# A change to a kernel

A Trainium2 kernel in raw Bass. Each change is traced through the code before it is run; then its result is given, and at the end why.

## The inputs

The reference program's inputs, by name, type and shape:

~~~text
x: float32 [12500, 256]
src: int32 [212500]
dst: int32 [212500]
edge_weight: float32 [212500]
L0_ffn_gamma: float32 [256]
L0_ffn_beta: float32 [256]
L0_ffn_Wr: float32 [256, 8]
L0_ffn_br: float32 [8]
L0_ffn_W1: float32 [8, 256, 512]
L0_ffn_b1: float32 [8, 512]
L0_ffn_W2: float32 [8, 512, 256]
L0_ffn_b2: float32 [8, 256]
~~~

## The kernel

This version passes the check below. Parts that the changes do not touch are left out, as marked.

~~~python
import numpy as np
import concourse.bass as bass
from concourse import mybir
from contextlib import ExitStack
F32 = mybir.dt.float32
F32R = mybir.dt.float32r
BF16 = mybir.dt.bfloat16
I32 = mybir.dt.int32
U32 = mybir.dt.uint32
ALU = mybir.AluOpType
ACT = mybir.ActivationFunctionType
AX = mybir.AxisListType
P = 128
N, D = 12500, 256
NEDGE = 212500
E, H = 8, 512
EPS = 1e-5
KD, KH = D // P, H // P
EROWS, ECOLS = 125, NEDGE // 125
EBLK = -(-ECOLS // P)
# ... lines 21 to 23 left out
ROW0 = 9
PICK = 8
ROUNDS = -(-EBLK * EROWS // PICK)
G = 7
TILES = -(-N // P)
GROUPS = TILES // G
PARTS = ((0, 4), (4, G))
PAIRS = [(s, min(s + 2, G)) for s in range(0, G, 2)]
NP = len(PAIRS)
LAST = N - (TILES - 1) * P
PAIR = 2 * P
NPAIR = (2 * N - E) // PAIR + E
CAP = (TILES + 2) * P
SPARE = 2
TABLE = NPAIR + 7
SLOTS = E * CAP + SPARE * P
META = 4
ROW = D + META
OUT_ROWS = N + PAIR
PIECES = E * KD
EARLY = 8
W2B = 2
BESIDE = GROUPS - 2
LATE = [(2, n) for n in range(BESIDE, PIECES)] + [(1, n) for n in range(EARLY, PIECES)]
LB = 5
ZB = 2
MB = 4
YB = 4
UN = 4
RZ = 3
TAIL = UN + NPAIR % UN
def wait_from(engine, sem, value):
    if not isinstance(value, int) or value > 0:
# ... lines 57 to 67 stand in the diff
PLACE_STEPS = 10
def experts(nc, engine, tile_expert, i):
    _, numbers = nc.values_load_multi_w_load_instructions(
        tile_expert[0:1, bass.ds(UN * i, 8)], engines=(engine.engine,), min_val=0, max_val=E - 1,
        skip_runtime_bounds_check_because="the table is cut off at the last expert")
    return numbers
class Steps:
    def __init__(self, engine, sem, start):
        self.engine, self.sem, self.start, self.n = engine, sem, start, 0
    def did(self, ins):
        ins.then_inc(self.sem, 1)
        self.n += 1
    def wait(self, apart=None):
        self.engine.wait_ge(self.sem, self.start + self.n)
        if apart is not None:
            self.engine.sem_inc(apart, 1)
    def then(self, ins):
        self.did(ins)
        self.wait()
def build(nc, x, src, dst, edge_weight, gamma, beta, Wr, br, W1, b1, W2, b2, out):
    ctx = ExitStack()
    with ctx:
        def sb(name, shape, dt):
            return ctx.enter_context(nc.sbuf_tensor(name, shape, dt))
        def sem(name):
            return ctx.enter_context(nc.semaphore(name))
        slots = nc.dram_tensor("slots", [SLOTS, ROW], F32, kind="Internal").ap()
# ... lines 95 to 100 left out
        onesb = sb("onesb", [P, P], BF16)
        before = sb("before", [P, P], BF16)
        iota_d = sb("iota_d", [P, D], F32)
# ... lines 104 to 128 left out
        wanted = sb("wanted", [P, PICK], U32)
# ... lines 130 to 135 left out
        n_max = sb("n_max", [1, 1], I32)
        bn6 = sb("bn6", [P, 2, G, 6], F32)
        mv = sb("mv", [P, 2, G, 2], F32)
        var_u = sb("var_u", [P, 2, G], F32)
# ... lines 140 to 163 stand in the diff
        tiles_f = sb("tiles_f", [P, E], F32)
        ends = sb("ends", [P, E], F32)
        jump = sb("jump", [P, E], F32)
# ... lines 167 to 174 stand in the diff
        wadd = sb("wadd", [P, 2], F32)
        b1T = sb("b1T", [P, E * KH], F32)
# ... lines 177 to 203 stand in the diff
        key_raw = raw[0]
# ... lines 205 to 217 stand in the diff
        zin = [sb(f"zin{i}", [P, 2, ROW], F32) for i in range(ZB)]
        xh = [sb(f"xh{i}", [P, KD * PAIR], F32R) for i in range(2)]
        xl = [sb(f"xl{i}", [P, KD * PAIR], F32R) for i in range(2)]
# ... lines 221 to 228 stand in the diff
        dve_passed = sem("dve_passed")
        pool_passed = sem("pool_passed")
        raw_in = [sem(f"raw_in{h}") for h in range(2)]
        small_in = sem("small_in")
# ... lines 233 to 253 left out
        stage2_in = [sem(f"stage2_in{i}") for i in range(W2B)]
        w2_high = sem("w2_high")
        w2_low = sem("w2_low")
        late_in = [sem(f"late_in{i}") for i in range(LB)]
# ... lines 258 to 266 left out
        x_in = [[sem(f"x_in{i}_{h}") for h in range(2)] for i in range(2)]
        x1_out = [sem(f"x1_out{h}") for h in range(2)]
# ... lines 269 to 282 left out
        place_step = sem("place_step")
        gap_ready = sem("gap_ready")
        egap_ready = sem("egap_ready")
        chosen_ready = sem("chosen_ready")
# ... lines 287 to 297 stand in the diff
        xh_ready = sem("xh_ready")
        xl_ready = sem("xl_ready")
        meta_step = sem("meta_step")
        yid_ready = sem("yid_ready")
        meta_ready = sem("meta_ready")
# ... lines 303 to 310 left out
        y_ready = sem("y_ready")
        y_out = [[sem(f"y_out{i}_{n}") for n in range(2)] for i in range(YB)]
        x_tiled = x[0:(TILES - 1) * P, :].rearrange("(n p) d -> p n d", p=P)
        out_tiled = out[0:(TILES - 1) * P, :].rearrange("(n p) d -> p n d", p=P)
        def load_edges(engine, a, i):
            rows = a.rearrange("(p c) -> p c", p=EROWS)
            for h, (left, right) in enumerate(EHALF):
                for lo, hi in EPARTS:
                    engine.dma_start(raw[i].bitcast(a.dtype)[lo:hi, left:right], rows[lo:hi, left:right]).then_inc(raw_in[h], 16)
        block = ctx.enter_context(nc.Block())
        @block.sync
        def _(sp):
# ... lines 323 to 328 left out
            def load_x(g, b, h, full=True):
                lo, hi = PARTS[h]
                if full or h == 0:
                    sp.dma_start(xg[b][:, lo:hi, :], x_tiled[:, bass.ds(g * G + lo, hi - lo), :]).then_inc(x_in[b][h], 16)
                else:
                    sp.dma_start(xg[b][:, lo:hi - 1, :], x_tiled[:, g * G + lo:g * G + hi - 1, :]).then_inc(x_in[b][h], 16)
                    sp.dma_start(xg[b][0:LAST, G - 1, :], x[(TILES - 1) * P:N, :]).then_inc(x_in[b][h], 16)
# ... lines 336 to 353 left out
            def load_late(m):
                b, (w, n) = m % LB, LATE[m]
                if m < W2B:
                    sp.wait_ge(w2_low, BESIDE - W2B + m + 1)
                elif m < LB:
                    sp.wait_ge(xT_mm, NP * GROUPS)
                else:
                    sp.wait_ge(late_low, m - LB + 1)
                    if LATE[m - LB][0] == 1:
                        sp.wait_ge(late_read, m - LB - (PIECES - BESIDE) + 1)
                if w == 2:
                    sp.dma_start(late[b].rearrange("p (k d) -> p k d", k=2), piece2(n)).then_inc(late_in[b], 16)
                else:
                    sp.dma_start(late[b], piece1(n)).then_inc(late_in[b], 16)
# ... lines 368 to 371 left out
            sp.wait_ge(block_turned, EBLK)
# ... lines 373 to 383 left out
            turn_over(GROUPS - 3, 1, full=False)
            load_w2(GROUPS - 4)
            turn_over(GROUPS - 2, 0, load=False)
            load_w2(GROUPS - 3)
            for m in range(LB):
                load_late(m)
            lo, hi = PARTS[1]
            sp.wait_ge(g_added, NP * GROUPS)
            sp.dma_start(out_tiled[:, (GROUPS - 1) * G:(GROUPS - 1) * G + lo, :], x1g[:, 0:lo, :]).then_inc(x1_out[0], 16)
            sp.dma_start(out_tiled[:, (GROUPS - 1) * G + lo:TILES - 1, :], x1g[:, lo:G - 1, :]).then_inc(x1_out[1], 16)
# ... lines 394 to 404 stand in the diff
                for h in range(2):
# ... lines 406 to 444 stand in the diff
            pool.wait_ge(s_const, 3)
            pool.affine_select(out=ident[:, :], in_=ident[:, :], compare_op=ALU.not_equal, fill=1.0,
                               base=0, pattern=[[-1, P]], channel_multiplier=1)
            pool.affine_select(out=before[:, :], in_=before[:, :], compare_op=ALU.is_gt, fill=0.0,
                               base=0, pattern=[[1, P]], channel_multiplier=-1)
            pool.memset(ones[:, :], 1.0)
            pool.iota(first_no[:, :], pattern=[[0, 1]], base=1 - ROW0 * ECOLS, channel_multiplier=1, allow_small_or_imprecise_dtypes=True)
# ... lines 452 to 461 left out
            pool.iota(tok[:, :], pattern=[[P, G]], base=0, channel_multiplier=1, allow_small_or_imprecise_dtypes=True).then_inc(s_const, 1)
            def low1(n):
                e, k = n // KD, n % KD
                wait_apart(pool, w1_high, n + 1, pool_passed)
                pool.tensor_tensor(w1l[:, e, k, :], stage[n], w1h[:, e, k, :].bitcast(F32), ALU.subtract).then_inc(w1_low, 1)
            def fetch(r):
                wait_apart(pool, wanted_ready, r + 1, pool_passed)
                for j in range(PICK):
                    pool.indirect_dma_start(pw[:, j:j + 1], None, edge_weight.rearrange("(n a) -> n a", a=1),
                                            bass.IndirectOffsetOnAxis(ap=wanted[:, j:j + 1], axis=0)).then_inc(weights_in, 16)
            fetch(0)
            pool.wait_ge(n_max_ready, 1)
            most = pool.value_load(n_max[0:1, 0:1], min_val=0, max_val=ECT)
            with pool.If(most > PICK):
                with pool.Fori(1, ROUNDS) as r:
# ... lines 477 to 482 stand in the diff
                wait_apart(pool, routed, g + 1, pool_passed)
                for s in range(G):
# ... lines 485 to 493 stand in the diff
                for c in range(YB):
                    if c != u and (c < u or not isinstance(i, int) or i > 0):
                        for n in range(2):
                            wait_apart(pool, y_out[c][n], 16 * (i if c < u else i - 1) + apart, pool_passed)
                wait_apart(pool, yid_ready, j + 1, pool_passed)
                for n in range(2):
                    wait_apart(pool, y_ready, 2 * j + n + 1, pool_passed)
                    pool.indirect_dma_start(out[:, :], bass.IndirectOffsetOnAxis(ap=yid[u % MB][:, n:n + 1], axis=0),
                                            ysb[u % YB][:, n, :], None, compute_op=ALU.add).then_inc(y_out[u % YB][n], 16)
            for h in range(2):
                pool.wait_ge(x1_out[h], 16 * (GROUPS + h))
            pool.wait_ge(filled, 16 * (E + 2))
# ... lines 506 to 509 left out
            with pool.Fori(2, NPAIR // UN) as i:
                for u in range(UN):
                    scatter_add(i, u)
            for u in range(NPAIR % UN):
                scatter_add(NPAIR // UN, u)
# ... lines 515 to 520 stand in the diff
                return bank[b][:, 0:n]
            pe.wait_ge(s_const, 4)
            for i in range(EBLK):
                if i % 7 == 0:
                    pe.wait_ge(keys_ready, i // 7 + 1)
                m = P if i < EBLK - 1 else ELAST
                nc.tensor.transpose(bank[i // 4][0:m, (i % 4) * P:(i % 4) * P + EROWS],
                                    key_raw[:, i * P:i * P + m], ident[0:EROWS, 0:EROWS]).then_inc(block_turned, 1)
            pe.wait_ge(block_out, 4)
            pe.wait_ge(wrg_ready, 1)
            for k in range(KD):
                last = nc.tensor.matmul(bank[6][:, 0:E], betb[:, k, :], wr[:, k, :], start=(k == 0), stop=(k == KD - 1))
            last.then_inc(lbias_mm, 1)
            def bias_columns(out_, w_, n):
                e, k = n // KD, n % KD
                for hb in range(KH):
                    at = E * KH * k + KH * e + hb
                    last = nc.tensor.matmul(out_[:, at:at + 1], w_[:, hb * P:(hb + 1) * P], bet[:, k:k + 1], start=True, stop=True)
                return last
            def bias(lo, hi):
                for n in range(lo, hi):
                    pe.wait_ge(stage_in[n], 16)
                    bias_columns(bank[7][:, 64:], stage[n], n).then_inc(w1_read, 1)
            def late_bias(lo, hi):
                for m in range(lo, hi):
                    if LATE[m][0] == 1:
                        pe.wait_ge(late_in[m % LB], 16 * (m // LB) + 16)
                        bias_columns(bank[6][:, 64:], late[m % LB], LATE[m][1]).then_inc(late_read, 1)
            bias(0, BIAS_FIRST)
            def pick_rows(r):
# ... lines 551 to 553 left out
                for q in range(2):
                    last = nc.tensor.matmul(bank[q], ones[:, :], diag_key[:, 4 * q:4 * q + 4, :].rearrange("p j n -> p (j n)"), start=True, stop=True)
                last.then_inc(rows_ready, 1)
            def product(turn_no, column):
                for j in range(PICK):
                    pe.wait_ge(hot_ready, PICK * turn_no + j + 1)
                    for m in range(KD):
                        last = nc.tensor.matmul(bank[4 + m][:, column:column + D], hot_s[j % 2][:, m * P:(m + 1) * P], hot_d[j % 2],
# ... lines 562 to 577 left out
            def turn(pair, source, target):
                for a, s in enumerate(range(*pair)):
                    for k in range(KD):
                        last = nc.tensor.transpose(target[:, a * D + k * P:a * D + (k + 1) * P], source[:, s, k * P:(k + 1) * P], ident[:, :])
                return last
            def turn_x(g, q):
# ... lines 584 to 586 left out
                turn(PAIRS[q], xn, bank[q % 2]).then_inc(xT_mm, 1)
            def edge_product(g, q):
                pe.wait_ge(xT_ready, NP * g + q + 1)
                wait_from(pe, g_added, used(g, q))
                for a in range(PAIRS[q][1] - PAIRS[q][0]):
                    for k in range(KD):
                        last = nc.tensor.matmul(bank[2 + q % 2][:, a * D:(a + 1) * D], xT[q % 2][:, a * D + k * P:a * D + (k + 1) * P], table[:, k, :],
                                                start=(k == 0), stop=(k == KD - 1))
                last.then_inc(g_ready, 1)
            def turn_z(g, q, b):
                pe.wait_ge(z_ready, G * g + PAIRS[q][1])
                turn(PAIRS[q], zg[b], bank[4 + q % 2]).then_inc(zT_mm, 1)
            def logits(g, q):
                pe.wait_ge(zT_ready, NP * g + q + 1)
                for a, s in enumerate(range(*PAIRS[q])):
                    for k in range(KD):
                        last = nc.tensor.matmul(bank[6][:, s * E:(s + 1) * E], zT[q % 2][:, a * D + k * P:a * D + (k + 1) * P], wrg[:, k, :],
                                                start=(k == 0), stop=(k == KD - 1))
                last.then_inc(logits_ready, 1)
# ... lines 606 to 611 left out
            def group(g, b, x_side=True, z_side=True, older=True):
# ... lines 613 to 617 left out
                    turn_x(g, 3)
                if older:
                    ranks(g - 2)
# ... lines 621 to 634 stand in the diff
            group(0, 0, z_side=False, older=False)
            group(1, 1, older=False)
            for g in range(2, GROUPS):
                group(g, g % 2)
            group(GROUPS, 0, x_side=False)
# ... lines 640 to 646 stand in the diff
            pe.wait_ge(w2_low, BESIDE)
            pe.wait_ge(late_low, len(LATE))
            def turn_pair(i, u):
                j, b = UN * i + u, u % 2
                pe.wait_ge(z_in[u % ZB], 16 * (UN // ZB) * i + 16 * (u // ZB) + 16)
                wait_from(pe, xl_ready, j - 1)
                for k in range(KD):
                    for n in range(2):
                        last = nc.tensor.transpose(bank[b][:, k * PAIR + n * P:k * PAIR + (n + 1) * P], zin[u % ZB][:, n, k * P:(k + 1) * P], ident[:, :])
                last.then_inc(zx_mm, 1)
            def up(i, u):
# ... lines 658 to 660 left out
                for q in range(2):
                    wait_from(pe, h_ready, 2 * (j - 2) + q + 1 if isinstance(i, int) else 2 * j + q - 3)
                    for m in range(2):
                        hb = 2 * q + m
                        for k in range(KD):
                            for w, xs in ((0, xh), (1, xh), (0, xl)):
                                last = nc.tensor.matmul(bank[2 + 2 * b + q][:, m * PAIR:(m + 1) * PAIR], w1s[b][:, w, k, hb * P:(hb + 1) * P],
                                                        xs[b][:, k * PAIR:(k + 1) * PAIR], start=(k == 0 and w == 0 and xs is xh),
                                                        stop=(k == KD - 1 and xs is xl))
                    last.then_inc(h_mm, 1)
# ... lines 671 to 709 left out
        def _(dve):
# ... lines 711 to 725 left out
            for k in range(KD):
                v.tensor_scalar(wrg[:, k, :], wr[:, k, :], gam[:, k:k + 1], None, ALU.mult)
                last = v.tensor_scalar(betb[:, k, :], ones[:, :], bet[:, k:k + 1], None, ALU.mult)
# ... lines 729 to 795 left out
            def pick_round(r, start, spare=None, second=None):
                first = spare is not None
# ... lines 798 to 885 left out
            def route(g, b, full=True):
                t = Steps(dve, route_step, ROUTE_STEPS * g)
                dve.wait_ge(logits_ready, NP * g + NP)
                t.did(v.tensor_tensor(lg[:, :, :], bank[6][:, 0:G * E].rearrange("p (s e) -> p s e", s=G), over_tiles(lbias[:, :]), ALU.add))
                yield
                for k, l in ((0, lg), (1, lg2)):
                    t.wait()
                    t.did(v.tensor_reduce(best[:, k, :], l[:, :, :], AX.X, ALU.max))
                    yield
                    t.wait()
                    t.did(v.tensor_tensor(tmp8[:, :, :], l[:, :, :], over_experts(best[:, k, :]), ALU.is_equal))
                    yield
                    t.wait()
                    t.did(v.tensor_tensor(tmp8[:, :, :], tmp8[:, :, :], over_tiles(first_e[:, :]), ALU.mult))
                    yield
                    t.wait()
                    t.did(v.tensor_reduce(which[:, k, :], tmp8[:, :, :], AX.X, ALU.max))
                    yield
                    t.wait()
                    t.did(v.tensor_tensor(oh[:, k, :, :], over_tiles(first_e[:, :]), over_experts(which[:, k, :]), ALU.is_equal))
                    yield
                    if k == 0:
                        t.wait()
                        t.did(v.scalar_tensor_tensor(out=lg2[:, :, :], in0=oh[:, 0, :, :], scalar=-3.0e38, in1=lg[:, :, :], op0=ALU.mult, op1=ALU.add))
                        yield
                v.tensor_tensor(gap[:, :], best[:, 1, :], best[:, 0, :], ALU.subtract).then_inc(gap_ready, 1)
                t.wait()
                by_tile = chosen[:, :, 1:G + 1].rearrange("p e s -> p s e")
                t.did(v.tensor_tensor(by_tile, oh[:, 0, :, :], oh[:, 1, :, :], ALU.add))
                if not full:
                    t.did(v.tensor_scalar(rowok[:, :], rowok[:, :], float(LAST), None, ALU.is_lt))
                    t.wait()
                    t.did(v.tensor_scalar(chosen[:, :, G], chosen[:, :, G], rowok[:, :], None, ALU.mult))
                yield
                t.wait(apart=dve_passed)
                v.tensor_tensor_scan(out=earlier[:, :, :].rearrange("p e s -> p (e s)"), data0=running[:, :, :].rearrange("p e s -> p (e s)"),
                                     data1=chosen[:, :, :].rearrange("p e s -> p (e s)"), initial=0.0, op0=ALU.mult, op1=ALU.add).then_inc(chosen_ready, 1)
                yield
                t.did(v.tensor_copy(zg[b][:, :, D], tok[:, :]))
                t.did(v.tensor_scalar(zg[b][:, :, D + 1], which[:, 0, :], -1.0, float(E), ALU.mult, ALU.add))
                t.wait()
                t.did(v.tensor_scalar(tok[:, :], tok[:, :], float(G * P), None, ALU.add))
                assert t.n == ROUTE_STEPS or not full, t.n
                yield
            def place(g, b):
                t = Steps(dve, place_step, PLACE_STEPS * g)
                dve.wait_ge(rank_ready, g + 1)
                t.did(v.tensor_tensor(rank[:, :, :], bank[7][:, 0:G * E].rearrange("p (e s) -> p s e", e=E), over_tiles(base_e[:, :]), ALU.add))
                t.did(v.tensor_copy(chosen[:, :, 0], earlier[:, :, G]))
                dve.wait_ge(egap_ready, g + 1)
                t.did(v.tensor_scalar(esum[:, :], egap[:, :], 1.0, None, ALU.add))
                yield
                t.wait()
                t.did(v.reciprocal(wtop[:, :], esum[:, :]))
                t.did(v.tensor_tensor(tmp8b[:, :, :], oh[:, 0, :, :], rank[:, :, :], ALU.mult))
                yield
                t.wait()
                t.did(v.tensor_copy(zg[b][:, :, D + 2], wtop[:, :]))
                t.did(v.tensor_tensor(wsec[:, :], egap[:, :], wtop[:, :], ALU.mult))
                with nc.allow_low_precision(reason="summed in float32, whole numbers below 2^24"):
                    t.did(v.tensor_reduce(pos[b][:, 0, :], tmp8b[:, :, :], AX.X, ALU.add))
                yield
                t.wait()
                t.did(v.tensor_tensor(zg[b][:, :, D + 3], wsec[:, :], wtop[:, :], ALU.subtract))
                t.did(v.tensor_tensor(tmp8b[:, :, :], oh[:, 1, :, :], rank[:, :, :], ALU.mult))
                yield
                t.wait()
                with nc.allow_low_precision(reason="summed in float32, whole numbers below 2^24"):
                    v.tensor_reduce(pos[b][:, 1, :], tmp8b[:, :, :], AX.X, ALU.add).then_inc(routed, 1)
                assert t.n == PLACE_STEPS, t.n
            def low_late(m):
                (w, n), a = LATE[m], late[m % LB]
                e, k = n // KD, n % KD
                dve.wait_ge(late_high, m + 1)
                if w == 2:
                    v.tensor_tensor(w2l[:, e, 2 * k:2 * k + 2, :], a.rearrange("p (k d) -> p k d", k=2),
                                    w2h[:, e, 2 * k:2 * k + 2, :].bitcast(F32), ALU.subtract).then_inc(late_low, 1)
                else:
                    v.scalar_tensor_tensor(out=w1l[:, e, k, :], in0=a, scalar=gam[:, k:k + 1], in1=w1h[:, e, k, :].bitcast(F32),
                                           op0=ALU.mult, op1=ALU.subtract).then_inc(late_low, 1)
# ... lines 966 to 973 stand in the diff
                    for _ in range(4):
                        fill(scales)
                for _ in places:
                    fill(scales)
                def add(q):
                    lo, hi = PAIRS[q]
                    if not first:
                        for h, part in enumerate(PARTS):
                            if lo == part[0]:
                                dve.wait_ge(x1_out[h], 16 * g)
                        dve.wait_ge(z_ready, G * (g - 1) + hi)
                    dve.wait_ge(g_ready, NP * g + q + 1)
                    v.tensor_tensor(x1g[:, lo:hi, :], bank[2 + q % 2][:, 0:(hi - lo) * D].rearrange("p (s d) -> p s d", d=D),
                                    xg[b][:, lo:hi, :], ALU.add).then_inc(g_added, 1)
# ... lines 988 to 1001 left out
                t.wait(apart=dve_passed)
# ... lines 1003 to 1006 left out
                t.wait()
# ... lines 1008 to 1013 left out
                t.wait()
# ... lines 1015 to 1017 left out
                for _ in router:
# ... lines 1019 to 1022 left out
                if g == GROUPS - 1:
                    low2(g - 2)
            group(0, 0, first=True)
            group(1, 1)
            for g in range(2, GROUPS - 2):
# ... lines 1028 to 1043 stand in the diff
            t.then(v.tensor_scalar(tiles_i[:, :], cnt_i[:, :], 8, None, ALU.arith_shift_right))
            t.then(v.tensor_copy(tiles_f[:, :], tiles_i[:, :]))
            t.did(v.tensor_tensor_scan(out=ends[:, :], data0=ones[:, 0:E], data1=tiles_f[:, :], initial=0.0, op0=ALU.mult, op1=ALU.add))
            t.did(v.tensor_scalar(jump[:, :], tiles_f[:, :], float(-PAIR), float(CAP), ALU.mult, ALU.add))
            t.then(v.tensor_scalar(tile_row[:, :], iota_d[:, 0:TABLE], float(PAIR), None, ALU.mult))
            for e in range(E):
                t.did(v.scalar_tensor_tensor(out=tile_e[:, :], in0=iota_d[:, 0:TABLE], scalar=ends[:, e:e + 1], in1=tile_e[:, :], op0=ALU.is_ge, op1=ALU.add))
                t.then(v.tensor_scalar(tmp_t[:, :], iota_d[:, 0:TABLE], ends[:, e:e + 1], jump[:, e:e + 1], ALU.is_ge, ALU.mult))
                t.then(v.tensor_tensor(tile_row[:, :], tile_row[:, :], tmp_t[:, :], ALU.add))
            v.tensor_scalar(tile_i[:, 0, :], tile_e[0:1, :], float(E - 1), None, ALU.min)
            v.tensor_scalar(tile_i[:, 1, :], tile_row[0:1, :], float(E * CAP), None, ALU.min).then_inc(tables_ready, 1)
            t = Steps(dve, turn_step, 0)
# ... lines 1056 to 1061 stand in the diff
                dve.wait_ge(z_in[b], 16 * (UN // ZB) * i + 16 * (u // ZB) + 16)
                wait_from(dve, y_ready, 2 * (j - MB + 1))
                wait_from(dve, meta_ready, j)
                v.scalar_tensor_tensor(out=wadd[:, :], in0=z[:, :, D + 1], scalar=tile_e[:, bass.ds(j, 1)], in1=z[:, :, D + 3],
                                       op0=ALU.not_equal, op1=ALU.mult).then_inc(meta_step, 1)
                v.tensor_copy(yrow[r][:, :], z[:, :, D]).then_inc(meta_step, 1)
                dve.wait_ge(meta_step, 2 * j + 2)
                v.tensor_tensor(ywt[r][:, :], wadd[:, :], z[:, :, D + 2], ALU.add).then_inc(meta_ready, 1)
            def y_rows(i, u):
                j, r = UN * i + u, u % MB
                for n in range(2):
                    wait_from(dve, y_out[u % MB][n], 16 * (i + u // UN))
                v.tensor_copy(yid[r][:, :], yrow[r][:, :]).then_inc(yid_ready, 1)
            def x_low(i, u):
                b = u % 2
                dve.wait_ge(xh_ready, UN * i + u + 1)
                v.tensor_tensor(xl[b][:, :], bank[b], xh[b][:, :].bitcast(F32), ALU.subtract).then_inc(xl_ready, 1)
            def w_stage(i, u, e):
                j, b = UN * i + u, u % 2
                wait_from(dve, h_mm, 2 * (j - 1))
                v.tensor_copy(w1s[b][:, :, :, :].rearrange("p w k h -> p (w k h)"), w1[:, bass.ds(e, 1), :, :, :].rearrange("p a w k h -> p (a w k h)")).then_inc(w_staged, 1)
            def h_low(i, u, q):
                j, b = UN * i + u, u % 2
                half = slice(q * 2 * PAIR, (q + 1) * 2 * PAIR)
                dve.wait_ge(hh_ready, 2 * j + q + 1)
# ... lines 1087 to 1095 stand in the diff
                    v.tensor_tensor(y, y, bank[6 + n][:, D:2 * D], ALU.add).then_inc(y_added, 1)
            def pair_step(i, u, es, left=UN):
                if left > 2:
                    x_low(i, u + 2)
# ... lines 1100 to 1108 left out
            for m in range(LB, len(LATE)):
# ... lines 1110 to 1113 left out
            half = EARLY // KD * KH
            for lo, hi, a in ((0, half, bank[7]), (half, E * KH, bank[6])):
                t.then(v.tensor_tensor(b1raw[:, lo:hi], a[:, 64 + lo:64 + hi], b1raw[:, lo:hi], ALU.add))
                last = v.tensor_tensor(b1T[:, lo:hi], a[:, 64 + E * KH + lo:64 + E * KH + hi], b1raw[:, lo:hi], ALU.add)
# ... lines 1118 to 1123 stand in the diff
            x_low(0, 0)
            x_low(0, 1)
            meta(0, 0)
            meta(0, 1)
# ... lines 1128 to 1132 left out
            with dve.Fori(1, NPAIR // UN - 1) as i:
# ... lines 1134 to 1140 left out
        def _(act):
# ... lines 1142 to 1144 left out
            act.wait_ge(s_const, 4)
# ... lines 1146 to 1148 left out
            for q in range(4):
                hi = min(4 * q + 4, EBLK)
                act.wait_ge(block_turned, hi)
                full = hi - 4 * q - (1 if q == 3 else 0)
# ... lines 1153 to 1186 left out
            def z_norm(g, s, b):
                nc.scalar.activation(zg[b][:, s, 0:D], x1g[:, s, :], ACT.Identity, scale=rs[:, 0, s:s + 1],
                                     bias=shift[:, 0, s:s + 1]).then_inc(z_ready, 1)
            def width(q):
                return (PAIRS[q][1] - PAIRS[q][0]) * D
            def x_copy(g, q):
                act.wait_ge(xT_mm, NP * g + q + 1)
                wait_from(act, g_ready, used(g, q))
                copy(xT[q % 2][:, 0:width(q)], bank[q % 2][:, 0:width(q)]).then_inc(xT_ready, 1)
            def z_copy(g, q):
                act.wait_ge(zT_mm, NP * g + q + 1)
                wait_from(act, logits_ready, used(g, q))
                copy(zT[q % 2][:, 0:width(q)], bank[4 + q % 2][:, 0:width(q)]).then_inc(zT_ready, 1)
# ... lines 1200 to 1202 left out
            def group(g, b, x_side=True, z_side=True, older=True):
# ... lines 1204 to 1215 left out
                    x_norm(g, 6, b)
                    x_copy(g, 2)
                if older:
# ... lines 1219 to 1235 stand in the diff
            for s in range(G):
                x_norm(0, s, 0)
            for n in range(BIAS_FIRST, EARLY):
                high1(n)
# ... lines 1240 to 1244 left out
            for g in range(2, GROUPS):
# ... lines 1246 to 1254 left out
            def x_high(i, u):
                j, b = UN * i + u, u % 2
                act.wait_ge(zx_mm, j + 1)
                wait_from(act, h_mm, 2 * (j - 1))
                copy(xh[b][:, :], bank[b]).then_inc(xh_ready, 1)
            def gelu(i, u, q, e):
# ... lines 1261 to 1263 left out
                for m in range(2):
                    hb = 2 * q + m
                    ins = nc.scalar.activation(hact[q][:, m * PAIR:(m + 1) * PAIR], bank[2 + 2 * b + q][:, m * PAIR:(m + 1) * PAIR], ACT.Gelu,
                                               bias=b1T[:, bass.ds(KH * e + hb, 1)])
                ins.then_inc(h_ready, 1)
            def h_high(i, u, q):
                j, b = UN * i + u, u % 2
                half = slice(q * 2 * PAIR, (q + 1) * 2 * PAIR)
                act.wait_ge(h_ready, 2 * j + q + 1)
                wait_from(act, y_mm, 2 * (j - 1))
                copy(hh[b][:, half], hact[q][:, :]).then_inc(hh_ready, 1)
            def y_scale(i, u):
                j, b = UN * i + u, u % 2
# ... lines 1277 to 1284 stand in the diff
                    h_high(i, u, q)
            def pair_step(i, u, es, left=UN):
                if left > 2:
                    x_high(i, u + 2)
                if not (isinstance(i, int) and i == 0 and u == 0):
                    y_scale(i, u - 1)
# ... lines 1291 to 1296 stand in the diff
            x_high(0, 1)
            hidden(0, 0, es[0])
            for u in range(UN):
                pair_step(0, u, es)
            with act.Fori(1, NPAIR // UN - 1) as i:
# ... lines 1302 to 1304 left out
            es = experts(nc, act, tile_i[:, 0, :], NPAIR // UN - 1)
# ... lines 1306 to 1310 left out
def kernel(**inputs):
# ... lines 1312 to 1315 left out
    for name in _INS:
        a = np.ascontiguousarray(inputs[name])
        arrays[f"in_{name}_dram"] = a
        args.append(nc.dram_tensor(f"in_{name}_dram", a.shape, mybir.dt.from_np(a.dtype), kind="ExternalInput").ap())
    args.append(nc.dram_tensor("out_0_dram", (OUT_ROWS, D), F32, kind="ExternalOutput").ap())
# ... lines 1321 to 1323 left out
~~~

## The check

Each version is built for the chip and then run in the instruction-level simulator with its race detector on. The run must end, and the outputs must be finite and agree with the reference within bounds. A version can fail by a data race, a semaphore race, a deadlock, NaN or inf, wrong values, a read of memory that it has not written, or a refusal by the build. The simulator fills memory that was never written with NaN and refuses most reads of bytes that still belong to an earlier tile. The race detector takes semaphore waits and drains, with what follows from them, as order. Queue order serves between TensorE's matmuls and transposes, except in the row-tile case below; on another engine it does not order a compute instruction's write after an earlier compute instruction's read, whatever the distance. It also counts as data races, when nothing orders them, two engines on one PSUM bank and 32-partition quadrant, reads included; two matmuls from different row tiles of one tiling mode into one bank and quadrant; and two Pool instructions in which different Q7 cores both read or both write the same 16 partitions, the cores being counted from each operand's start partition. A wait on an engine's compute instruction covers its earlier compute instructions. Most reads of SBUF or PSUM bytes last written under another tensor's name are refused, padding included.

## Change 1, to the kernel above

~~~diff
--- before.py
+++ after.py
@@ -57,11 +57,14 @@
         engine.wait_ge(sem, value)
 def used(g, q):
     return NP * g + max(q - 1, 0)
+def ring(g):
+    return g % RZ if g < GROUPS - 1 else RZ
 def wait_apart(engine, sem, value, apart):
     engine.wait_ge(sem, value)
     engine.sem_inc(apart, 1)
 BIAS_FIRST = 3
 PER_ROUND = 28
+LAST_SENDS = 16 * 2 * G
 X_STEPS = 26
 STATS_STEPS = 26
 ROUTE_STEPS = 16
@@ -140,24 +143,18 @@
         rs_a = sb("rs_a", [P, 2, G], F32)
         rs = sb("rs", [P, 2, G], F32)
         shift = sb("shift", [P, 2, G], F32)
-        lg = sb("lg", [P, G, E], F32)
-        lg2 = sb("lg2", [P, G, E], F32)
-        tmp8 = sb("tmp8", [P, G, E], F32)
-        tmp8b = sb("tmp8b", [P, G, E], F32)
-        oh = sb("oh", [P, 2, G, E], F32)
         best = sb("best", [P, 2, G], F32)
         which = sb("which", [P, 2, G], F32)
         chosen = sb("chosen", [P, E, G + 1], BF16)
         earlier = sb("earlier", [P, E, G + 1], BF16)
         running = sb("running", [P, E, G + 1], BF16)
         rowok = sb("rowok", [P, 1], F32)
-        rank = sb("rank", [P, G, E], F32)
         gap = sb("gap", [P, G], F32)
         egap = sb("egap", [P, G], F32)
         esum = sb("esum", [P, G], F32)
         wtop = sb("wtop", [P, G], F32)
         wsec = sb("wsec", [P, G], F32)
-        pos = [sb(f"pos{i}", [P, 2, G], U32) for i in range(RZ)]
+        pos = [sb(f"pos{i}", [P, 2, G], U32) for i in range(RZ + 1)]
         cnt = sb("cnt", [P, E], F32)
         cnt_i = sb("cnt_i", [P, E], I32)
         tiles_i = sb("tiles_i", [P, E], I32)
@@ -167,8 +164,8 @@
         tile_e = sb("tile_e", [P, TABLE], F32)
         tile_i = sb("tile_i", [1, 2, TABLE], I32)
         turn_i = sb("turn_i", [1, TABLE], I32)
+        need_i = sb("need_i", [1, TABLE], I32)
         tail_i = sb("tail_i", [1, E], I32)
-        filler = sb("filler", [P, 2, ROW], F32)
         ywt = [sb(f"ywt{i}", [P, 2], F32) for i in range(MB)]
         yrow = [sb(f"yrow{i}", [P, 2], F32) for i in range(MB)]
         yid = [sb(f"yid{i}", [P, 2], U32) for i in range(MB)]
@@ -177,27 +174,34 @@
         def front(name, shape, dt):
             return front_ctx.enter_context(nc.sbuf_tensor(name, shape, dt))
         front_ctx = ExitStack()
+        XG = G * D
+        ECT = EBLK * EROWS
+        stage2_all = front("stage2_all", [P, W2B * H], F32)
+        arena_s = front("arena_s", [P, 2 * ECT], F32)
+        hots = front("hots", [P, 4 * D], F32)
+        lg = front("lg", [P, G, E], F32)
+        lg2 = front("lg2", [P, G, E], F32)
+        tmp8 = front("tmp8", [P, G, E], F32)
+        tmp8b = front("tmp8b", [P, G, E], F32)
+        rank = front("rank", [P, G, E], F32)
+        oh = front("oh", [P, 2, G, E], F32)
+        stage_more = front("stage_more", [P, H], F32)
+        arena_z = front("arena_z", [P, RZ * G * ROW], F32)
+        arena_x = front("arena_x", [P, 3 * XG], F32)
         table = front("table", [P, KD, D], F32)
-        stage2_all = front("stage2_all", [P, W2B * H], F32)
-        XG = G * D
-        arena_x = front("arena_x", [P, 3 * XG], F32)
-        arena_z = front("arena_z", [P, RZ * G * ROW], F32)
-        stage_more = front("stage_more", [P, H], F32)
-        hots = front("hots", [P, 4 * D], F32)
-        xg = [arena_x[:, b * XG:(b + 1) * XG].rearrange("p (s d) -> p s d", s=G) for b in range(2)]
-        xn = arena_x[:, 2 * XG:3 * XG].rearrange("p (s d) -> p s d", s=G)
+        xg = [arena_x[:, (2 - b) * XG:(3 - b) * XG].rearrange("p (s d) -> p s d", s=G) for b in range(2)]
+        xn = arena_x[:, 0:XG].rearrange("p (s d) -> p s d", s=G)
         stage2 = [stage2_all[:, i * H:(i + 1) * H] for i in range(W2B)]
         stage = [arena_z[:, G * ROW + i * H:G * ROW + (i + 1) * H] for i in range(EARLY - 1)] + [stage2[0]]
-        late = stage2 + [arena_x[:, 2 * XG + i * H:2 * XG + (i + 1) * H] for i in range(LB - W2B)]
+        late = stage2 + [arena_x[:, i * H:(i + 1) * H] for i in range(LB - W2B)]
         betb = arena_z[:, 2 * H:2 * H + KD * P].rearrange("p (k m) -> p k m", k=KD)
         table_id = stage_more.rearrange("p (k d) -> p k d", k=KD)
+        filler = hots[:, 0:2 * ROW].rearrange("p (n d) -> p n d", n=2)
         hot_s = [hots[:, i * D:(i + 1) * D] for i in range(2)]
         hot_d = [hots[:, (2 + i) * D:(3 + i) * D] for i in range(2)]
-        ECT = EBLK * EROWS
         place_raw = arena_z[0:EROWS, 0:ECOLS].bitcast(I32)
         diag_key = arena_z[:, 0:PICK * P].rearrange("p (j n) -> p j n", j=PICK)
         zg = [arena_z[:, b * G * ROW:(b + 1) * G * ROW].rearrange("p (s d) -> p s d", s=G) for b in range(RZ)]
-        arena_s = front("arena_s", [P, 2 * ECT], F32)
         score = arena_s[:, 0:ECT]
         junk = arena_s[:, ECT:2 * ECT]
         raw = [arena_x[0:EROWS, 0:ECOLS], arena_x[0:EROWS, ECOLS:2 * ECOLS]]
@@ -205,13 +209,17 @@
         diag_no = junk[:, 0:PICK * P].rearrange("p (j n) -> p j n", j=PICK)
         later = [junk[:, 0:PICK * P], arena_z[:, 0:PICK * P]]
         newer = junk[:, PICK * P:PICK * P + KD * D].bitcast(I32).rearrange("p (k d) -> p k d", k=KD)
-        counted = arena_x[:, 2 * XG:2 * XG + ECT]
+        counted = arena_x[:, 0:ECT]
         xT = [arena_s[:, 2 * i * D:2 * (i + 1) * D] for i in range(2)]
         zT = [arena_s[:, 4 * D:6 * D], stage_more[:, :]]
         x1g = arena_s[:, 6 * D:6 * D + XG].rearrange("p (s d) -> p s d", s=G)
         tile_row = arena_s[:, 0:TABLE]
         tmp_t = arena_s[:, TABLE:2 * TABLE]
         since = arena_s[0:1, 2 * TABLE:3 * TABLE]
+        need = arena_s[0:1, 3 * TABLE:4 * TABLE]
+        full_i = arena_s[0:1, 4 * TABLE:4 * TABLE + E].bitcast(I32)
+        full_f = arena_s[0:1, 4 * TABLE + E:4 * TABLE + 2 * E]
+        stop = arena_s[0:1, 4 * TABLE + 2 * E:4 * TABLE + 3 * E]
         front_ctx.close()
         w1s = [sb(f"w1s{i}", [P, 2, KD, H], F32R) for i in range(2)]
         b2all = sb("b2all", [P, E, D], F32)
@@ -221,8 +229,9 @@
         hact = [sb(f"hact{i}", [P, 2 * PAIR], F32) for i in range(2)]
         hh = [sb(f"hh{i}", [P, KH * PAIR], F32R) for i in range(2)]
         hl = [sb(f"hl{i}", [P, KH * PAIR], F32R) for i in range(2)]
-        ysum = [sb(f"ysum{i}", [P, 2 * D], F32) for i in range(2)]
         ysb = [sb(f"ysb{i}", [P, 2, D], F32) for i in range(YB)]
+        zlast = sb("zlast", [P, G * ROW], F32)
+        zg.append(zlast.rearrange("p (s d) -> p s d", s=G))
         psum = ctx.enter_context(nc.psum_tensor("psum", [P, 8, 512], F32))
         bank = [psum[:, i, :] for i in range(8)]
         s_const = sem("s_const")
@@ -287,11 +296,15 @@
         rank_ready = sem("rank_ready")
         routed = sem("routed")
         sent = [sem(f"sent{i}") for i in range(RZ)]
+        sent_last = sem("sent_last")
         count_mm = sem("count_mm")
         count_step = sem("count_step")
         tables_ready = sem("tables_ready")
         turn_step = sem("turn_step")
         turns_ready = sem("turns_ready")
+        need_step = sem("need_step")
+        needs_ready = sem("needs_ready")
+        filler_ready = sem("filler_ready")
         filled = sem("filled")
         z_in = [sem(f"z_in{i}") for i in range(ZB)]
         zx_mm = sem("zx_mm")
@@ -394,11 +407,11 @@
             sp.dma_start(out[(TILES - 1) * P:N, :], x1g[0:LAST, G - 1, :]).then_inc(x1_out[1], 16)
             for m in range(LB, len(LATE)):
                 load_late(m)
-            sp.wait_ge(s_const, 4)
+            sp.wait_ge(filler_ready, 2)
             sp.dma_start(out[N:OUT_ROWS, :].rearrange("(n p) d -> p n d", p=P), filler[:, :, 0:D]).then_inc(filled, 16)
             sp.dma_start(slots[E * CAP:SLOTS, :].rearrange("(n p) d -> p n d", p=P), filler[:, :, :]).then_inc(filled, 16)
             sp.wait_ge(tables_ready, 1)
-            for e in range(E):
+            for e in range(E // 2):
                 r = sp.value_load(tail_i[0:1, e:e + 1], min_val=0, max_val=E * CAP)
                 sp.dma_start(slots[bass.ds(r, PAIR), :].rearrange("(n p) d -> p n d", p=P), filler[:, :, :]).then_inc(filled, 16)
             for b in range(2):
@@ -406,39 +419,37 @@
                     sp.wait_ge(x_in[b][h], 16 * GROUPS // 2 + 16 * (b + h == 2))
             sp.wait_ge(filled, 16 * (E + 2))
             for b in range(RZ):
-                sp.wait_ge(sent[b], 16 * 2 * G * len(range(b, GROUPS, RZ)))
+                sp.wait_ge(sent[b], 16 * 2 * G * len(range(b, GROUPS - 1, RZ)))
             sp.wait_ge(late_low, len(LATE))
             sp.wait_ge(late_read, PIECES - EARLY)
             def pair_row(i, u):
                 return sp.value_load(tile_i[0:1, 1, bass.ds(UN * i + u, 1)], min_val=0, max_val=SLOTS - PAIR)
-            def load_z(r, u):
+            def load_z(i, u):
+                r = pair_row(i, u)
+                if not (isinstance(i, int) and i == 0 and u < ZB):
+                    sp.wait_ge(zx_mm, UN * i + u - ZB + 1)
+                    sp.wait_ge(meta_ready, UN * i + u - ZB + 1)
+                sp.wait_ge(sent_last, sp.value_load(need_i[0:1, bass.ds(UN * i + u, 1)], min_val=16, max_val=LAST_SENDS))
                 sp.dma_start(zin[u % ZB][:, :, :], slots[bass.ds(r, PAIR), :].rearrange("(p n) d -> p n d", n=2)).then_inc(z_in[u % ZB], 16)
             for h in range(2):
                 sp.wait_ge(x1_out[h], 16 * (GROUPS + h))
+            sp.wait_ge(needs_ready, 1)
             for u in range(ZB):
-                load_z(pair_row(0, u), u)
+                load_z(0, u)
             sp.dma_start(b2all[:, :, :], b2.rearrange("(a e) d -> a e d", a=1).to_broadcast([P, E, D])).then_inc(b2_in, 16)
-            def next_z(i, u):
-                r = pair_row(i, u)
-                sp.wait_ge(zx_mm, UN * i + u - ZB + 1)
-                sp.wait_ge(meta_ready, UN * i + u - ZB + 1)
-                load_z(r, u)
             for u in range(ZB, UN):
-                next_z(0, u)
+                load_z(0, u)
             with sp.Fori(1, NPAIR // UN) as i:
                 for u in range(UN):
-                    next_z(i, u)
+                    load_z(i, u)
             for u in range(NPAIR % UN):
-                next_z(NPAIR // UN, u)
+                load_z(NPAIR // UN, u)
         @block.gpsimd
         def _(pool):
             for i in range(EBLK):
                 lo, hi = i * P, min((i + 1) * P, ECOLS)
-                pool.iota(place_raw[:, lo:hi], pattern=[[0, hi - lo]], base=(ROW0 << 20) + (i << 16), channel_multiplier=1 << 20)
-            pool.memset(filler[:, :, 0:D], 0.0)
-            pool.memset(filler[:, :, D + 1:ROW], 0.0).then_inc(s_const, 1)
-            for n in range(2):
-                pool.iota(filler[:, n, D:D + 1], pattern=[[0, 1]], base=N + n * P, channel_multiplier=1, allow_small_or_imprecise_dtypes=True)
+                last = pool.iota(place_raw[:, lo:hi], pattern=[[0, hi - lo]], base=(ROW0 << 20) + (i << 16), channel_multiplier=1 << 20)
+            last.then_inc(s_const, 1)
             pool.memset(ident[:, :], 0.0).then_inc(s_const, 1)
             pool.memset(onesb[:, :], 1.0)
             pool.memset(before[:, :], 1.0).then_inc(s_const, 1)
@@ -477,6 +488,10 @@
                     with pool.If(most > PICK * r):
                         fetch(r)
             pool.wait_ge(table_ready, 1)
+            pool.memset(filler[:, :, 0:D], 0.0)
+            pool.memset(filler[:, :, D + 1:ROW], 0.0)
+            for n in range(2):
+                pool.iota(filler[:, n, D:D + 1], pattern=[[0, 1]], base=N + n * P, channel_multiplier=1, allow_small_or_imprecise_dtypes=True).then_inc(filler_ready, 1)
             for n in range(EARLY):
                 low1(n)
             def send(g, b, full=True):
@@ -485,9 +500,9 @@
                     n = P if full or s < G - 1 else LAST
                     for k in range(2):
                         pool.indirect_dma_start(slots[:, :], bass.IndirectOffsetOnAxis(ap=pos[b][0:n, k, s:s + 1], axis=0),
-                                                zg[b][0:n, s, :], None).then_inc(sent[b], 16)
+                                                zg[b][0:n, s, :], None).then_inc(sent[b] if b < RZ else sent_last, 16)
             for g in range(GROUPS):
-                send(g, g % RZ, full=(g < GROUPS - 1))
+                send(g, ring(g), full=(g < GROUPS - 1))
             def scatter_add(i, u):
                 j = UN * i + u
                 apart = 16 if isinstance(i, int) and i < 2 else pool.value_load(turn_i[0:1, bass.ds(j, 1)], min_val=0, max_val=16)
@@ -515,6 +530,7 @@
             for c in range(YB):
                 for n in range(2):
                     pool.wait_ge(y_out[c][n], 16 * ((NPAIR - c + YB - 1) // YB))
+            pool.wait_ge(sent_last, LAST_SENDS)
         @block.tensor
         def _(pe):
             def wide(b, n):
@@ -621,14 +637,14 @@
                 if x_side:
                     edge_product(g, 1)
                 if z_side:
-                    turn_z(g - 1, 0, (g - 1) % RZ)
-                    turn_z(g - 1, 1, (g - 1) % RZ)
+                    turn_z(g - 1, 0, ring(g - 1))
+                    turn_z(g - 1, 1, ring(g - 1))
                     logits(g - 1, 0)
                 for q in range(2, NP):
                     if x_side:
                         edge_product(g, q)
                     if z_side:
-                        turn_z(g - 1, q, (g - 1) % RZ)
+                        turn_z(g - 1, q, ring(g - 1))
                         logits(g - 1, q - 1)
                 if z_side:
                     logits(g - 1, NP - 1)
@@ -640,7 +656,8 @@
             ranks(GROUPS - 1)
             late_bias(0, 2 * LB - 1)
             pe.wait_ge(routed, GROUPS)
-            nc.tensor.matmul(bank[6][:, 0:E], onesb[:, :], earlier[:, :, G], start=True, stop=True).then_inc(count_mm, 1)
+            nc.tensor.matmul(bank[6][:, 0:E], onesb[:, :], earlier[:, :, G], start=True, stop=True)
+            nc.tensor.matmul(bank[6][:, E:2 * E], onesb[:, :], earlier[:, :, 0], start=True, stop=True).then_inc(count_mm, 1)
             pe.wait_ge(tables_ready, 1)
             late_bias(2 * LB - 1, len(LATE))
             pe.wait_ge(w1_low, EARLY)
@@ -966,8 +983,8 @@
             def group(g, b, first=False, last=False, loads=1):
                 t = Steps(dve, stats_step, STATS_STEPS * g)
                 scales = iter(()) if last else second_scales if first else x_scales(g + 1, 1 - b, loads)
-                router = iter(()) if first else route(g - 1, (g - 1) % RZ)
-                places = iter(()) if g < 2 else place(g - 2, (g - 2) % RZ)
+                router = iter(()) if first else route(g - 1, ring(g - 1))
+                places = iter(()) if g < 2 else place(g - 2, ring(g - 2))
                 def fill(steps):
                     next(steps, None)
                 if not first:
@@ -1028,16 +1045,17 @@
                 group(g, g % 2)
             group(GROUPS - 2, 0, loads=2)
             group(GROUPS - 1, 1, last=True)
-            for _ in place(GROUPS - 2, (GROUPS - 2) % RZ):
+            for _ in place(GROUPS - 2, ring(GROUPS - 2)):
                 pass
             for m in range(LB):
                 low_late(m)
-            for _ in route(GROUPS - 1, (GROUPS - 1) % RZ, full=False):
+            for _ in route(GROUPS - 1, ring(GROUPS - 1), full=False):
                 pass
-            for _ in place(GROUPS - 1, (GROUPS - 1) % RZ):
+            for _ in place(GROUPS - 1, ring(GROUPS - 1)):
                 pass
             t = Steps(dve, count_step, 0)
             dve.wait_ge(count_mm, 1)
+            t.did(v.tensor_copy(full_i[:, :], bank[6][0:1, E:2 * E]))
             t.then(v.tensor_copy(cnt[:, :], bank[6][:, 0:E]))
             t.did(v.tensor_tensor(tail_i[:, :], cnt[0:1, :], base_e[0:1, :], ALU.add))
             t.then(v.tensor_scalar(cnt_i[:, :], cnt[:, :], float(PAIR - 1), None, ALU.add))
@@ -1056,6 +1074,16 @@
             t.then(v.scalar_tensor_tensor(out=since[:, :], in0=tile_e[0:1, :], scalar=float(-CAP), in1=tile_row[0:1, :], op0=ALU.mult, op1=ALU.add))
             t.then(v.scalar_tensor_tensor(out=since[:, :], in0=tile_e[0:1, :], scalar=float(E), in1=since[:, :], op0=ALU.is_lt, op1=ALU.mult))
             v.tensor_scalar(turn_i[:, :], since[:, :], float((YB - 1) * PAIR), 16.0, ALU.is_lt, ALU.mult).then_inc(turns_ready, 1)
+            t = Steps(dve, need_step, 0)
+            t.did(v.tensor_tensor(stop[:, :], ends[0:1, :], tiles_f[0:1, :], ALU.subtract))
+            t.did(v.tensor_scalar(need[:, :], tile_e[0:1, :], -1.0, None, ALU.mult))
+            t.wait()
+            t.then(v.tensor_scalar(full_i[:, :], full_i[:, :], 8, None, ALU.arith_shift_right))
+            t.then(v.tensor_copy(full_f[:, :], full_i[:, :]))
+            t.then(v.tensor_tensor(stop[:, :], stop[:, :], full_f[:, :], ALU.add))
+            for e in range(E):
+                t.then(v.scalar_tensor_tensor(out=need[:, :], in0=iota_d[0:1, 0:TABLE], scalar=stop[:, e:e + 1], in1=need[:, :], op0=ALU.is_ge, op1=ALU.add))
+            v.tensor_scalar(need_i[:, :], need[:, :], float(LAST_SENDS - 16), 16.0, ALU.mult, ALU.add).then_inc(needs_ready, 1)
             def meta(i, u):
                 j, b, r = UN * i + u, u % ZB, u % MB
                 z = zin[b]
@@ -1087,9 +1115,8 @@
                 v.tensor_tensor(hl[b][:, half], hact[q][:, :], hh[b][:, half].bitcast(F32), ALU.subtract).then_inc(hl_ready, 1)
             def y_bias(i, u, e):
                 j, b = UN * i + u, u % 2
-                wait_from(dve, y_ready, 2 * (j - 1))
                 for n in range(2):
-                    y = ysum[b][:, n * D:(n + 1) * D]
+                    y = ysb[u % YB][:, n, :]
                     dve.wait_ge(y_mm, 2 * j + n + 1)
                     v.tensor_tensor(y, bank[6 + n][:, 0:D], b2all[:, bass.ds(e, 1), :].rearrange("p a d -> p (a d)"), ALU.add).then_inc(y_first, 1)
                     dve.wait_ge(y_first, 2 * j + n + 1)
@@ -1118,6 +1145,8 @@
             last.then_inc(bias_ready, 1)
             dve.wait_ge(late_low, len(LATE))
             dve.wait_ge(tables_ready, 1)
+            for h in range(2):
+                dve.wait_ge(x1_out[h], 16 * (GROUPS + h))
             es = experts(nc, dve, tile_i[:, 0, :], 0)
             w_stage(0, 0, es[0])
             w_stage(0, 1, es[1])
@@ -1219,17 +1248,18 @@
                     exp_gap(g - 2)
                 if z_side:
                     act.wait_ge(z_scale_ready, g)
-                    wait_from(act, sent[(g - 1) % RZ], 16 * 2 * G * ((g - 1) // RZ))
+                    if g < GROUPS:
+                        wait_from(act, sent[ring(g - 1)], 16 * 2 * G * ((g - 1) // RZ))
                     for s in range(4):
-                        z_norm(g - 1, s, (g - 1) % RZ)
+                        z_norm(g - 1, s, ring(g - 1))
                     z_copy(g - 1, 0)
                 if x_side:
                     x_copy(g, 3)
                 if z_side:
-                    z_norm(g - 1, 4, (g - 1) % RZ)
-                    z_norm(g - 1, 5, (g - 1) % RZ)
+                    z_norm(g - 1, 4, ring(g - 1))
+                    z_norm(g - 1, 5, ring(g - 1))
                     z_copy(g - 1, 1)
-                    z_norm(g - 1, 6, (g - 1) % RZ)
+                    z_norm(g - 1, 6, ring(g - 1))
                     z_copy(g - 1, 2)
                     z_copy(g - 1, 3)
             act.wait_ge(x_scale_ready, 1)
@@ -1277,8 +1307,7 @@
                 act.wait_ge(meta_ready, j + 1)
                 for n in range(2):
                     act.wait_ge(y_added, 2 * j + n + 1)
-                    wait_from(act, y_out[u % YB][n], 16 * (i + u // UN))
-                    nc.scalar.activation(ysb[u % YB][:, n, :], ysum[b][:, n * D:(n + 1) * D], ACT.Copy, scale=ywt[u % MB][:, n:n + 1]).then_inc(y_ready, 1)
+                    nc.scalar.activation(ysb[u % YB][:, n, :], ysb[u % YB][:, n, :], ACT.Copy, scale=ywt[u % MB][:, n:n + 1]).then_inc(y_ready, 1)
             def hidden(i, u, e):
                 for q in range(2):
                     gelu(i, u, q, e)
@@ -1291,6 +1320,10 @@
                 if left > 1:
                     hidden(i, u + 1, es[u + 1])
             act.wait_ge(tables_ready, 1)
+            act.wait_ge(filler_ready, 2)
+            for e in range(E // 2, E):
+                r = act.value_load(tail_i[0:1, e:e + 1], min_val=0, max_val=E * CAP)
+                act.dma_start(slots[bass.ds(r, PAIR), :].rearrange("(n p) d -> p n d", p=P), filler[:, :, :]).then_inc(filled, 16)
             act.wait_ge(bias_ready, 1)
             es = experts(nc, act, tile_i[:, 0, :], 0)
             x_high(0, 0)
~~~

### Trace

1. Hunks in order.
- Helpers: `ring(g)` is g % 3 for g < 13 and 3 for g = 13. `LAST_SENDS` = 16·2·7 = 224.
- `lg`, `lg2`, `tmp8`, `tmp8b`, `rank` and `oh` move into the front arena, and `pos` gains a fourth entry.
- `need_i` is new. `filler` becomes a view of `hots`.
- The front order changes: `xn` is now the first third of `arena_x`, `xg[1]` the second, `xg[0]` the third. `late` and `counted` follow `xn`. New views `need`, `full_i`, `full_f` and `stop` lie in `arena_s`.
- `ysum` goes; `zlast` is added and becomes `zg[3]`.
- Semaphores `sent_last`, `need_step`, `needs_ready` and `filler_ready` are added.
- SP: half the tail fills move to ACT; `sent` totals cover 13 groups; `load_z` waits on `sent_last` for a loaded number.
- Pool: `filler` is written after `table_ready`; the last group's sends raise `sent_last`.
- PE: a second count matmul writes bank 6, columns 8 to 16.
- DVE: builds the `need_i` table, makes `y_bias` write `ysb`, and adds `x1_out` waits. ACT: `y_scale` works in place.

2. Constants. TILES = 98, GROUPS = 14, LAST = 84, NPAIR = 105, TABLE = 112, ECT = 1750, ROW = 260. The highest new `arena_s` element is 448 + 24 = 472, inside 3500.

3. Front layout in bytes: `stage2_all` 0–4096, `arena_s` to 18096, `hots` to 22208, the small tensors to 23776, `stage_more` to 25824, `arena_z` to 47664, `arena_x` to 69184, `table` to 71232. Later layer: `w1s` to 16384, `b2all` to 24576, `zin` to 28736, `xh` to 32832, `xl` to 36928, `hact` to 41024, `hh` to 49216, `hl` to 57408, `ysb` to 65600, `zlast` to 72880. Growth past the front is under 2 KiB; the total of the unseen tensors cannot be formed.

4. Does `zlast` overwrite anything live? It covers `arena_x` elements from 4480, which is part of `xg[0]`, then `table`. Group 13 uses `xg[1]`, and `xg[0]` last serves group 12. ACT writes `zlast` after `act.wait_ge(z_scale_ready, g)` with g = 14, the scale of group 13's statistics; these come after `add`, which waits `g_ready` and so follows the last `table` read. That dependency covers both old uses.

5. `counted` now overlays `raw[0]` and 50 columns of `raw[1]`. Its accesses are left out. It has the shape of `score`, and `xg[0]` overlaid `raw` before with loads after `sp.wait_ge(block_turned, EBLK)`. The printed lines show no conflict, though they cannot exclude one.

6. `filler` in `hots`: Pool writes it after `table_ready`, which depends on the products that read the hot buffers. Two iotas raise `filler_ready` to 2 and cover the earlier memsets; SP and ACT wait for 2. `b2all` overwrites these bytes, but SP first waits `filled` at 16·10, and 2 + 4 + 4 fills give exactly 160. `s_const` still reaches 3 and then 4: the last `place_raw` iota replaces the filler memset's increment.

7. Tail fills on ACT read `tail_i` after `tables_ready`. An expert has at most 12500 rows and CAP is 12800, so a tail of 256 rows does not reach the next expert.

8. Count: chosen[:, :, 0] was set to the previous total by `place(12)`, so `earlier[:, :, 0]` at group 13 is the count through group 12. Per-partition counts stay at most 98, exact in BF16. Columns 8–16 of bank 6 lie below the biases at 64, and the Trainium skill's PSUM page says `first_mm` clears bits and leaves data, so stored biases survive. PE waits `tables_ready` before the next bank 6 write.

9. Table: `stop` = start + floor(before/256). `need` is the number of experts with j ≥ stop, less those with j ≥ end. It is 1 in a pair that may hold last-group rows and 0 in a full earlier pair; past all experts it is 8 − 8 = 0. `need_i` is thus 224 or 16. Each dependent step uses `t.then` or `t.wait()`. `need` lies under `w1s[0]`; the later `t.then` on `b1raw` waits for a later DVE instruction, which closes the read before `w_stage` writes.

10. Old send buffers: groups per buffer are 5, 4 and 4. SP waits all three totals before `zin` overwrites `zg[0]`; `hact` and `hh` follow through `z_in` and the PE work. `lg` to `oh` lie under `b2all`, and SP's `needs_ready` wait covers `place(13)`.

11. Removed waits: `y_scale` lost the `y_out` wait and `y_bias` the `y_ready` wait. `ysb[u % YB]` is rewritten four pairs later, after the scatter reads it. `y_rows` on DVE waits both `y_out[u % MB][n]`, and MB = YB = 4. Whether `y_rows` precedes `y_bias` is in the left-out part of `pair_step`. ACT's in-place scale waits `y_added`. `x1g`, under `w1s[1]` and `b2all`, is covered by the new `x1_out` waits on DVE and the existing ones on SP.

12. Does `sent_last` have a well-defined wait? Pool issues 14 indirect DMAs with `.then_inc(sent[b] if b < RZ else sent_last, 16)` and no wait on one before the next. SP runs `sp.wait_ge(sent_last, sp.value_load(need_i[...]))`. For a full first pair j = 0, the value is 16. Sends 0 to 13 are all possibly in flight. `needs_ready` comes from DVE and orders none of their completions.

13. Can different increments meet 16? The Trainium skill's DMA page says nothing orders DMAs across the 16 engines, and that two in-flight DMAs on one semaphore can fill each other's count. Send 0, send 5, or a mixture of single steps can bring the count to 16. This matches a wait that different increments can meet. Data is not harmed, because those pairs need no last-group row; pairs that do use 224, the total.

14. Does the passing code contain the same shape? Printed DMA waits take a total (`filled`, the `sent` batch) or use one semaphore per transfer in flight (`y_out[c][n]`, `late_in[b]`). For `sent`, z_norm waits 224·k, and the buffer's next sends come only after it. The partial wait on `sent_last` is therefore new.

15. Deadlock: Pool's sends precede its scatters, so 224 arrives; ACT's fills need only DVE and Pool results. Register waits on a loaded value already exist in `scatter_add`.

16. Ranking: the arena moves close on the printed waits, with `counted` and the `y_rows` order unseen. The threshold of 16 among 14 unordered increments is present on every schedule for a full first pair j = 0. The forecast is a semaphore race at the `sent_last` wait. The remaining doubt is whether the detector treats Pool's sends as ordered increments.

Verdict before the run: it fails with a semaphore race (chance of passing: 40 in 100).

### Result

The version failed with a semaphore race.

~~~text
SemaphoreRace: SP (I-9177) waits for semaphore $181 sent_last >= 16, which can be met by Pool (I-1291) (incremented it to 16) and also by Pool (I-1330) (incremented it to 224): on hardware the wait may pass after either.
~~~

## Trying a fix

Steps 12 and 13 found it: for need 0, SP's I-9177 waits `sent_last` >= 16 while Pool's fourteen sends, I-1291 (to 16) through I-1330 (to 224), are all in flight. One send must complete before Pool issues the other thirteen.

~~~diff
--- before.py
+++ after.py
@@ -502,4 +502,6 @@
                         pool.indirect_dma_start(slots[:, :], bass.IndirectOffsetOnAxis(ap=pos[b][0:n, k, s:s + 1], axis=0),
                                                 zg[b][0:n, s, :], None).then_inc(sent[b] if b < RZ else sent_last, 16)
+                        if b == RZ and s == 0 and k == 0:
+                            wait_apart(pool, sent_last, 16, pool_passed)
             for g in range(GROUPS):
                 send(g, ring(g), full=(g < GROUPS - 1))
~~~

Only the first send can now bring `sent_last` to 16; the other thirteen are ordered after that counted increment. The total stays 224, so `need_i` and the final wait keep their values, and no space is added. Pool's new wait needs only its own send, so it adds no deadlock. Remaining doubts are loads of full pairs beside sends in flight, the order of `y_rows` and `y_bias`, and the left-out uses of `counted`. Chance of passing: 77 in 100.

The patched version passed the check.

The pass bears out the cause; no chip run of the patched version was made. The patch removes the ambiguous wait by an order that the data likely does not need, and gives up the overlap of the last group's first send with the other thirteen. "One send must complete before Pool issues the other thirteen" is too strong: SP could instead skip the wait on `sent_last` where `need` is 0. The pass also meets the forecast's doubts about left-out lines, as far as this check reaches.

## Why change 1 failed

The rule comes from the checker's message, with the settled order rule for counts: an increment that a wait did not count is safe when it is ordered after the wait, or after the increments that the wait counted; here the other sends were neither. Before the change, SP waited for the full total of every `sent` buffer before its first load, and `z_norm` waited for a buffer's full total before the buffer was used again.

Likely only the checker objects: a pair with the low threshold wants no last-group row, its earlier rows are covered by the `sent[b]` totals, and pairs that want one wait for the full total. The rank code is partly left out, and no chip run is shown.

The trace in hindsight. Steps 12 and 13 decided it and hold. The message settles step 16's doubt: Pool's sends do not count as ordered increments here. Step 13's "Data is not harmed" rests on ranks that run group by group, whose code is partly left out. Steps 5 and 11 left `counted` and the place of `y_rows` in `pair_step` unseen; the patch touches neither, and the patched version passes, so the checker likely has no complaint there.

To carry over. When a wait's threshold is loaded from a table, list every value it can take and check that the increments it counts are fixed, with every later one ordered after them or after the wait; a small value used as "no wait" is ambiguous while several DMAs on that semaphore are in flight and different ones can meet it.
